# A change to a kernel

A Trainium2 kernel in raw Bass. Each change is traced through the code before it is run; then its result is given, and at the end why.

## The inputs

From the reference program:

~~~python
kernel_name = 'mk_adj_preln_d2_adj_r2_57a03e'
_drawn_inputs = setup_inputs
def setup_inputs(seed: int=0):
    np.random.seed(seed)
    _w = jnp.asarray
    def _rec_inputs():
        import jax
        import jax.numpy as jnp
        _gk = jax.random.key(seed)
        x = -0.0002928 + 1 * jax.random.normal(jax.random.fold_in(_gk, 1), (8192, 256), jnp.float32)
        _a = jax.random.bernoulli(jax.random.fold_in(_gk, 2), 0.00195312, (8192, 8192))
        _a = jnp.logical_or(_a, jnp.swapaxes(_a, -1, -2))
        _a = jnp.logical_or(_a, jnp.eye(8192, dtype=bool))
        _af = _a.astype(jnp.float32)
        _af = _af * jax.random.uniform(jax.random.fold_in(_gk, 3), (8192, 8192), jnp.float32, 0.05, 5.41998)
        adj = _af
        return (x, adj)
    x, adj = _rec_inputs()
    def _L0_gnn_setup():
        import jax, jax.numpy as jnp
        import numpy as np
        N = 4096
        D = 256
        EPS = 1e-12
        key = jax.random.key(seed)
        k1, k2 = jax.random.split(key)
        cur = jax.random.normal(k1, (N, D), dtype=jnp.float32)
        incidence_m = jax.random.normal(k2, (N, N), dtype=jnp.float32)
        return {'cur': cur, 'incidence_m': incidence_m}
    _L0_gnn_all = _L0_gnn_setup()
    _L0_gnn_in = {k: v for k, v in _L0_gnn_all.items() if k in ()}
    del _L0_gnn_all
    def _L1_gnn_setup():
        import jax, jax.numpy as jnp
        import numpy as np
        N = 8192
        D_IN = 256
        D_OUT = 256
        AVG_DEG = 32.0
        key = jax.random.key(seed)
        k1, k2, k3, k4 = jax.random.split(key, 4)
        p = AVG_DEG / N
        adjacency = (jax.random.uniform(k1, (N, N)) < p).astype(jnp.float32)
        adjacency = jnp.maximum(adjacency, adjacency.T)
        node_degree = jnp.sum(adjacency, axis=1, keepdims=True) + 1.0
        x = jax.random.normal(k2, (N, D_IN), dtype=jnp.float32)
        W = jax.random.normal(k3, (D_IN, D_OUT), dtype=jnp.float32) * (1.0 / np.sqrt(D_IN))
        b = jax.random.normal(k4, (D_OUT,), dtype=jnp.float32) * 0.01
        return {'x': x, 'adjacency': adjacency, 'node_degree': node_degree, 'W': W, 'b': b}
    _L1_gnn_all = _L1_gnn_setup()
    _L1_gnn_in = {k: v for k, v in _L1_gnn_all.items() if k in ('W', 'b')}
    del _L1_gnn_all
    return {'x': x, 'adj': adj, 'L1_gnn_W': _L1_gnn_in['W'], 'L1_gnn_b': _L1_gnn_in['b']}
def setup_inputs(seed=0):
    import zlib
    import numpy as np
    out = dict(_drawn_inputs(seed))
    spreads = {}
    factors = {'L1_gnn_b': 8.0}
    for name, (base, spread) in spreads.items():
        noise = np.random.default_rng([zlib.crc32(name.encode()), seed]).standard_normal(out[name].shape)
        drawn = base * np.exp(spread * noise) if base else spread * noise
        out[name] = jnp.asarray(drawn.astype(out[name].dtype))
    for name, factor in factors.items():
        out[name] = (out[name] * factor).astype(out[name].dtype)
    return out
~~~

## The kernel

This version passes the check below.

~~~python
import concourse.bass as bass
from concourse import mybir
from contextlib import ExitStack
def gnn_two_layer_kernel(
    nc: bass.Bass,
    x: bass.AP,
    adj_t: bass.AP,
    w: bass.AP,
    b: bass.AP,
    out: bass.AP,
):
    fp32, fp16, u32 = mybir.dt.float32, mybir.dt.float16, mybir.dt.uint32
    ALU = mybir.AluOpType
    ACT = mybir.ActivationFunctionType
    AX = mybir.AxisListType
    P = 128
    N, D = x.shape
    UNITS = N // P
    KT = N // P
    CHUNKS = 4
    SUBS = 8
    KPC, KPS = KT // CHUNKS, KT // SUBS
    CW, SW = KPC * P, KPS * P
    RAW = 2 * CHUNKS
    RING = 4
    MASKED = (0, 3, 6)
    ADDED = tuple(s for s in range(SUBS) if s not in MASKED)
    NA = len(ADDED)
    AHEAD = SUBS + 2
    COUNT = AHEAD + 3
    GX = KT // SUBS
    HS = 2048.0
    LN_EPS, NORM_EPS = 1e-5, 1e-12
    ONE = 2 * D
    HALF = UNITS // 2
    x_tiles = x.rearrange("(t p) d -> t p d", p=P)
    x_groups = x.rearrange("(g t p) d -> g p t d", p=P, t=GX)
    adj_rows = adj_t.rearrange("u c p f -> (u c p) f")
    x1_dram = nc.dram_tensor("x1_dram", [N, D], fp32, kind="Internal").ap()
    g_dram = nc.dram_tensor("g_dram", [N, 2 * D], fp16, kind="Internal").ap()
    g_chunks = g_dram.rearrange("(c t p) d -> c p t d", p=P, t=KPC)
    ctx = ExitStack()
    with ctx:
        def sb(name, shape, dt):
            return ctx.enter_context(nc.sbuf_tensor(name, shape, dt))
        def pb(name):
            return ctx.enter_context(nc.psum_tensor(name, [P, 512], fp32))
        def sem(name):
            return ctx.enter_context(nc.semaphore(name))
        H = sb("H", [P, KT, 2 * D + 2], fp16)
        raw = sb("raw", [P, RAW, CW], fp32)
        a_hi = sb("a_hi", [P, RING, SW], fp16)
        a_lo = sb("a_lo", [P, RING, SW], fp16)
        pos_keep = sb("pos_keep", [P, 2, len(MASKED), SW], fp16)
        pos_tmp = sb("pos_tmp", [P, 2, SW], fp16)
        nz_tmp = sb("nz_tmp", [P, 2, SW], fp16)
        abs_tmp = sb("abs_tmp", [P, SW], fp32)
        inc = sb("inc", [P, 2, SW], fp32)
        r_row = sb("r_row", [P, 2, P], fp32)
        asum = sb("asum", [P, 2, SUBS + 1], fp32)
        amax = sb("amax", [P, 2, SUBS + 1], fp32)
        am = sb("am", [P, 1], fp32)
        am1 = sb("am1", [P, 1], fp32)
        ebits = sb("ebits", [P, 1], u32)
        scale = sb("scale", [P, UNITS], fp32)
        sc_now = sb("sc_now", [P, 2], fp32)
        un_now = sb("un_now", [P, 2], fp32)
        stats = sb("stats", [P, GX, 6], fp32)
        mv = sb("mv", [P, GX, 2], fp32)
        nt = sb("nt", [P, GX], fp32)
        sd = sb("sd", [P, GX], fp32)
        nw = sb("nw", [P, GX], fp32)
        rs = sb("rs", [P, 2, GX], fp32)
        nb = sb("nb", [P, 2, GX], fp32)
        cnt = sb("cnt", [P, 2], fp32)
        cnt_sq = sb("cnt_sq", [P, 2], fp32)
        cnt_r0 = sb("cnt_r0", [P, 2], fp32)
        cnt_n = sb("cnt_n", [P, 2], fp32)
        cnt_r = sb("cnt_r", [P, 2, 2], fp32)
        diag = sb("diag", [P, P], fp32)
        deg_r = sb("deg_r", [P, 1], fp32)
        agg_t = sb("agg_t", [P, UNITS], fp32)
        self_t = sb("self_t", [P, UNITS], fp32)
        mean_t = sb("mean_t", [P, UNITS], fp32)
        rstd_t = sb("rstd_t", [P, UNITS], fp32)
        rden = sb("rden", [P, 1], fp32)
        st1 = sb("st1", [P, 6], fp32)
        mark = sb("mark", [P, 1], fp32)
        mv1 = sb("mv1", [P, 2], fp32)
        ve = sb("ve", [P, 1], fp32)
        ve_s = sb("ve_s", [P, 1], fp32)
        ve_r = sb("ve_r", [P, 1], fp32)
        ve_n = sb("ve_n", [P, 1], fp32)
        rs_g = sb("rs_g", [P, 1], fp32)
        unit_row = sb("unit_row", [P, 2, 2], fp16)
        ones_f = sb("ones_f", [P, P], fp32)
        ident = sb("ident", [P, P], fp32)
        xz = sb("xz", [P, max(3 * GX, 20) * D], fp32)
        xg = xz[:, 0:2 * GX * D].rearrange("p (b t d) -> p b t d", b=2, d=D)
        zt = xz[:, 2 * GX * D:3 * GX * D].rearrange("p (t d) -> p t d", d=D)
        taken = [0]
        def take(words):
            taken[0] += words
            return xz[:, taken[0] - words:taken[0]]
        x_in = take(2 * D).rearrange("p (b d) -> p b d", b=2)
        x1_o = take(2 * D).rearrange("p (b d) -> p b d", b=2)
        g_o = take(2 * D).bitcast(fp16).rearrange("p (b d) -> p b d", b=2)
        agg = take(D + 2)
        num = take(D + 2)
        z1 = take(D)
        hc = take(D)
        pooled = take(D)
        pooled_t = take(D)
        y = take(D)
        w_sb = take(D // P * D).rearrange("p (c d) -> p c d", d=D)
        b_sb = take(D)
        ps_a = [pb("ps_a0"), pb("ps_a1")]
        ps_m = [pb("ps_m0"), pb("ps_m1")]
        ps_c = [pb("ps_c0"), pb("ps_c1")]
        ps_r = pb("ps_r")
        ps_t, ps_o = ps_m
        raw_in = [sem(f"raw_in{i}") for i in range(RAW)]
        xg_in = [sem("xg_in0"), sem("xg_in1")]
        x_in_got = [sem("x_in_got0"), sem("x_in_got1")]
        x1_st = [sem("x1_st0"), sem("x1_st1")]
        g_st = [sem("g_st0"), sem("g_st1")]
        g_in = [sem(f"g_in{i}") for i in range(CHUNKS)]
        w_in = sem("w_in")
        ident0 = sem("ident0")
        const_set = sem("const_set")
        ones_h = sem("ones_h")
        ln_step = sem("ln_step")
        ln_var = sem("ln_var")
        ln_sd = sem("ln_sd")
        ln_rs = sem("ln_rs")
        z_done = sem("z_done")
        h_hi = sem("h_hi")
        h_done = sem("h_done")
        abs_done = sem("abs_done")
        nz_done = sem("nz_done")
        pos_done = sem("pos_done")
        counted = sem("counted")
        amax_done = sem("amax_done")
        sc_step = sem("sc_step")
        scale_done = sem("scale_done")
        cnt_done = sem("cnt_done")
        cnt_root = sem("cnt_root")
        cnt_step = sem("cnt_step")
        diag_done = sem("diag_done")
        r_mat = sem("r_mat")
        r_row_done = sem("r_row_done")
        half_done = sem("half_done")
        inc_done = sem("inc_done")
        hi_done = sem("hi_done")
        lo_done = sem("lo_done")
        sub_done = sem("sub_done")
        agg_done = sem("agg_done")
        num_done = sem("num_done")
        ep_step = sem("ep_step")
        x1_done = sem("x1_done")
        ve_done = sem("ve_done")
        ve_root = sem("ve_root")
        g_done = sem("g_done")
        own1 = sem("own1")
        pool_done = sem("pool_done")
        tp_done = sem("tp_done")
        tc_done = sem("tc_done")
        o_done = sem("o_done")
        y_done = sem("y_done")
        res_done = sem("res_done")
        block = ctx.enter_context(nc.Block())
        def is_zero(v):
            return isinstance(v, int) and v == 0
        def sub_at(par, s):
            return raw[:, CHUNKS * par + s // 2, (s % 2) * SW:(s % 2 + 1) * SW]
        def pos_at(par, s):
            return pos_keep[:, par, MASKED.index(s), :] if s in MASKED else pos_tmp[:, s % 2, :]
        def fills(u, par):
            return (u - par) // 2 + 1 if isinstance(u, int) else u
        @block.sync
        def _(sp):
            def load_chunk(v, j, src_unit, par, first=False):
                if not first:
                    sp.wait_ge(lo_done, SUBS * (v - 2) + 2 * j + 2)
                row = (src_unit * CHUNKS + j) * P
                sp.dma_start(raw[:, CHUNKS * par + j, :], adj_rows[bass.ds(row, P), :])\
                    .then_inc(raw_in[CHUNKS * par + j], 16)
            def load_xg(g):
                if g >= 2:
                    sp.wait_ge(z_done, GX * (g - 1))
                sp.dma_start(xg[:, g % 2, :, :], x_groups[g]).then_inc(xg_in[g % 2], 16)
            load_xg(0)
            for j in range(CHUNKS):
                load_chunk(0, j, 0, 0, first=True)
            load_xg(1)
            for j in range(CHUNKS):
                load_chunk(1, j, 1, 1, first=True)
            for g in range(2, SUBS):
                load_xg(g)
            def store0(u, par):
                sp.wait_ge(x1_done, u + 1)
                sp.dma_start(x1_dram[bass.ds(u * P, P), :], x1_o[:, par, :]).then_inc(x1_st[par], 16)
                sp.wait_ge(g_done, u + 1)
                sp.dma_start(g_dram[bass.ds(u * P, P), :], g_o[:, par, :]).then_inc(g_st[par], 16)
            def step0(u, par, first=False, wrap=False, last=False):
                for j in range(CHUNKS):
                    load_chunk(u + 2, j, u + 2 - UNITS if wrap else u + 2, par)
                if first:
                    sp.wait_ge(h_done, KT)
                    sp.dma_start(x_in[:, 0, :], x_tiles[0]).then_inc(x_in_got[0], 16)
                    sp.dma_start(w_sb[:, :, :], w.rearrange("(c p) n -> p c n", p=P)).then_inc(w_in, 16)
                    sp.dma_start(b_sb[:, :], b.partition_broadcast(P)).then_inc(w_in, 16)
                else:
                    store0(u - 1, 1 - par)
                if not last:
                    sp.dma_start(x_in[:, 1 - par, :], x[bass.ds((u + 1) * P, P), :])\
                        .then_inc(x_in_got[1 - par], 16)
            step0(0, 0, first=True)
            with nc.sync.Fori(0, HALF - 2) as i:
                step0(2 * i + 1, 1)
                step0(2 * i + 2, 0)
            step0(UNITS - 3, 1)
            step0(UNITS - 2, 0, wrap=True)
            step0(UNITS - 1, 1, wrap=True, last=True)
            for c in range(CHUNKS):
                if c == CHUNKS - 1:
                    store0(UNITS - 1, 1)
                sp.wait_ge(sub_done, SUBS * (UNITS - 1) + 2 * c + 2)
                for par in range(2):
                    sp.wait_ge(g_st[par], 16 * (KPC * (c + 1) // 2))
                sp.dma_start(H[:, c * KPC:(c + 1) * KPC, 0:2 * D], g_chunks[c]).then_inc(g_in[c], 16)
            for par in range(2):
                sp.wait_ge(x1_st[par], 16 * HALF)
                sp.dma_start(x_in[:, par, :], x1_dram[par * P:(par + 1) * P, :]).then_inc(x_in_got[par], 16)
            def store1(u, par):
                sp.wait_ge(res_done, u + 1)
                sp.dma_start(out[bass.ds(u * P, P), :], x1_o[:, par, :]).then_inc(x1_st[par], 16)
            def step1(u, par, first=False, more=True, last=False):
                if more:
                    for j in range(CHUNKS):
                        load_chunk(UNITS + u + 2, j, u + 2, par)
                if not first:
                    store1(u - 1, 1 - par)
                    if not last:
                        sp.dma_start(x_in[:, 1 - par, :], x1_dram[bass.ds((u + 1) * P, P), :])\
                            .then_inc(x_in_got[1 - par], 16)
            step1(0, 0, first=True)
            with nc.sync.Fori(0, HALF - 2) as i:
                step1(2 * i + 1, 1)
                step1(2 * i + 2, 0)
            step1(UNITS - 3, 1)
            step1(UNITS - 2, 0, more=False)
            step1(UNITS - 1, 1, more=False, last=True)
            store1(UNITS - 1, 1)
            for par in range(2):
                sp.wait_ge(x1_st[par], 16 * UNITS)
                sp.wait_ge(g_st[par], 16 * HALF)
        @block.gpsimd
        def _(pool):
            nc.gpsimd.memset(ident[:, :], 0.0).then_inc(ident0, 1)
            nc.gpsimd.memset(asum[:, :, SUBS:SUBS + 1], 1.0).then_inc(ident0, 1)
            nc.gpsimd.memset(unit_row[:, :, :], 0.0).then_inc(ident0, 1)
            nc.gpsimd.memset(ones_f[:, :], 1.0).then_inc(const_set, 1)
            nc.gpsimd.memset(H[:, :, ONE:ONE + 1], HS).then_inc(ones_h, 1)
            pool.wait_ge(ident0, 3)
            nc.gpsimd.memset(unit_row[:, 0, 0:1], 1.0).then_inc(const_set, 1)
            nc.gpsimd.memset(unit_row[:, 1, 1:2], 1.0).then_inc(const_set, 1)
            nc.gpsimd.affine_select(out=ident[:, :], in_=ident[:, :], compare_op=ALU.not_equal, fill=1.0,
                                    base=0, pattern=[[-1, P]], channel_multiplier=1).then_inc(const_set, 1)
            for u in range(UNITS):
                pool.wait_ge(abs_done, SUBS * (u + 1))
                nc.gpsimd.partition_all_reduce(amax[:, u % 2, :], asum[:, u % 2, :], P,
                                               bass.bass_isa.ReduceOp.max).then_inc(amax_done, 1)
        @block.scalar
        def _(act):
            def look(m, par, s, uses, first=False):
                if s % 2 == 0:
                    act.wait_ge(raw_in[CHUNKS * par + s // 2], 16 * uses)
                if not is_zero(m):
                    act.wait_ge(nz_done, m)
                nc.scalar.activation(abs_tmp[:, :], sub_at(par, s), ACT.Abs,
                                     accum_out=asum[:, par, s:s + 1]).then_inc(abs_done, 1)
                act.wait_ge(abs_done, m + 1)
                if not first:
                    act.wait_ge(counted, m - 1)
                nc.scalar.activation(nz_tmp[:, s % 2, :], abs_tmp[:, :], ACT.Sign).then_inc(nz_done, 1)
            def split_hi(v, par, s, src, free=True):
                if free:
                    act.wait_ge(sub_done, SUBS * v + s - RING + 1)
                nc.scalar.activation(a_hi[:, s % RING, :], src, ACT.Copy,
                                     scale=sc_now[:, par:par + 1]).then_inc(hi_done, 1)
            def roots(u):
                act.wait_ge(cnt_done, u + 1)
                nc.scalar.activation(cnt_sq[:, :], cnt[:, :], ACT.Sqrt).then_inc(cnt_root, 1)
            def ln_root(g):
                act.wait_ge(ln_var, g + 1)
                nc.scalar.activation(sd[:, :], nt[:, :], ACT.Sqrt).then_inc(ln_sd, 1)
            def features(g, t0, t1):
                act.wait_ge(ln_rs, 2 * (g + 1))
                for t in range(t0, t1 + 1):
                    n = g * GX + t
                    if t < t1:
                        if n >= GX:
                            act.wait_ge(h_done, n - GX + 1)
                        nc.scalar.activation(zt[:, t, :], xg[:, g % 2, t, :], ACT.Identity,
                                             bias=nb[:, g % 2, t:t + 1], scale=rs[:, g % 2, t:t + 1])\
                            .then_inc(z_done, 1)
                    if t > t0:
                        act.wait_ge(z_done, n)
                        nc.scalar.activation(H[:, n - 1, D:2 * D], zt[:, t - 1, :], ACT.Relu).then_inc(h_hi, 1)
            def epilogue0(u, par):
                act.wait_ge(sub_done, SUBS * (u + 1))
                if not is_zero(u):
                    act.wait_ge(num_done, u)
                nc.scalar.activation(agg[:, 0:D + 1], ps_a[par][:, 0:D + 1], ACT.Copy,
                                     scale=un_now[:, par:par + 1]).then_inc(agg_done, 1)
            def ve_roots(u):
                act.wait_ge(ve_done, u + 1)
                nc.scalar.activation(ve_s[:, :], ve[:, :], ACT.Sqrt).then_inc(ve_root, 1)
            def step0(u, par, half, first=False, ahead=SUBS):
                for s in range(SUBS):
                    if first:
                        mid = (GX + 1) // 2
                        features(s, 0, mid)
                        if s < SUBS - 1:
                            ln_root(s + 1)
                        if mid < GX:
                            features(s, mid, GX)
                    if s < ahead:
                        over = (s + AHEAD) // SUBS
                        look(SUBS * u + s + AHEAD, (par + over) % 2, (s + AHEAD) % SUBS,
                             half + (par + over) // 2 + 1)
                    if s == 5 and not first:
                        ve_roots(u - 1)
                    if s == 6 and ahead:
                        roots(u + 1)
                    if s == 0:
                        act.wait_ge(scale_done, u + 1)
                    if s in ADDED:
                        act.wait_ge(inc_done, NA * u + ADDED.index(s) + 1)
                        src = inc[:, s % 2, :]
                    else:
                        src = sub_at(par, s)
                    split_hi(u, par, s, src, free=not (first and s < RING))
                    if s == 0:
                        act.wait_ge(r_mat, u + 1)
                        nc.scalar.activation(r_row[:, par, :], ps_r[:, 0:P], ACT.Copy).then_inc(r_row_done, 1)
                    if s == RING - 1 and not first:
                        epilogue0(u - 1, 1 - par)
            for m in range(AHEAD):
                look(m, m // SUBS, m % SUBS, 1, first=m < 2)
            roots(0)
            ln_root(0)
            step0(0, 0, 0, first=True)
            step0(1, 1, 0)
            step0(2, 0, 1)
            with nc.scalar.Fori(1, HALF - 2) as i:
                step0(2 * i + 1, 1, i)
                step0(2 * i + 2, 0, i + 1)
            step0(UNITS - 3, 1, HALF - 2)
            step0(UNITS - 2, 0, HALF - 1, ahead=2 * SUBS - AHEAD)
            step0(UNITS - 1, 1, HALF - 1, ahead=0)
            def turn(u):
                act.wait_ge(tp_done, u + 1)
                if not is_zero(u):
                    act.wait_ge(o_done, u)
                nc.scalar.activation(pooled_t[:, :], ps_t[:, 0:D], ACT.Copy).then_inc(tc_done, 1)
            def step1(u, par, uses, first=False):
                act.wait_ge(scale_done, UNITS + u + 1)
                for s in range(SUBS):
                    if s % 2 == 0:
                        act.wait_ge(raw_in[CHUNKS * par + s // 2], 16 * uses)
                    split_hi(UNITS + u, par, s, sub_at(par, s))
                    if s == RING - 1 and first:
                        epilogue0(UNITS - 1, 1)
                        ve_roots(UNITS - 1)
                    if s == SUBS - 2 and not first:
                        turn(u - 1)
            step1(0, 0, HALF + 1, first=True)
            step1(1, 1, HALF + 1)
            step1(2, 0, HALF + 2)
            with nc.scalar.Fori(1, HALF - 1) as i:
                step1(2 * i + 1, 1, HALF + i + 1)
                step1(2 * i + 2, 0, HALF + i + 2)
            step1(UNITS - 1, 1, UNITS)
            turn(UNITS - 1)
        @block.vector
        def _(dve):
            def link(ins, step_sem, count):
                ins.then_inc(step_sem, 1)
                dve.wait_ge(step_sem, count)
            def ln_stats(g):
                dve.wait_ge(xg_in[g % 2], 16 * (g // 2 + 1))
                for t in range(GX):
                    last = nc.vector.bn_stats(stats[:, t, :], xg[:, g % 2, t, :])
                link(last, ln_step, 6 * g + 1)
                for t in range(GX):
                    last = nc.vector.bn_aggr(mv[:, t, :], stats[:, t, :])
                link(last, ln_step, 6 * g + 2)
                nc.vector.tensor_scalar(nt[:, :], mv[:, :, 1], LN_EPS, None, ALU.add).then_inc(ln_var, 1)
            def ln_factors(g, part):
                r, n = rs[:, g % 2, :], nw[:, :]
                base = 6 * g + 2
                if part == 0:
                    dve.wait_ge(ln_sd, g + 1)
                    nc.vector.reciprocal(r, sd[:, :]).then_inc(ln_step, 1)
                if part == 1:
                    dve.wait_ge(ln_step, base + 1)
                    nc.vector.tensor_tensor(n, nt[:, :], r, ALU.mult).then_inc(ln_step, 1)
                if part == 2:
                    dve.wait_ge(ln_step, base + 2)
                    nc.vector.tensor_tensor(n, n, r, ALU.mult).then_inc(ln_step, 1)
                if part == 3:
                    dve.wait_ge(ln_step, base + 3)
                    nc.vector.tensor_scalar(n, n, -0.5 * HS, 1.5 * HS, ALU.mult, ALU.add).then_inc(ln_step, 1)
                if part == 4:
                    dve.wait_ge(ln_step, base + 4)
                    nc.vector.tensor_tensor(r, r, n, ALU.mult).then_inc(ln_rs, 1)
                if part == 5:
                    dve.wait_ge(ln_rs, 2 * g + 1)
                    nc.vector.scalar_tensor_tensor(out=nb[:, g % 2, :], in0=mv[:, :, 0], scalar=-1.0, in1=r,
                                                   op0=ALU.mult, op1=ALU.mult).then_inc(ln_rs, 1)
            def features_lo(g):
                for t in range(max(GX, 6)):
                    if t < GX:
                        n = g * GX + t
                        dve.wait_ge(h_hi, n + 1)
                        nc.vector.scalar_tensor_tensor(out=H[:, n, 0:D], in0=zt[:, t, :], scalar=0.0,
                                                       in1=H[:, n, D:2 * D], op0=ALU.max, op1=ALU.subtract)\
                            .then_inc(h_done, 1)
                    if t < 6 and g < SUBS - 1:
                        ln_factors(g + 1, t)
            def mask(m, par, s, uses, first=False):
                if s % 2 == 0:
                    dve.wait_ge(raw_in[CHUNKS * par + s // 2], 16 * uses)
                if s in ADDED and not first:
                    dve.wait_ge(counted, m - 1)
                nc.vector.tensor_scalar(pos_at(par, s), sub_at(par, s), 0.0, None, ALU.is_gt)\
                    .then_inc(pos_done, 1)
            def find_scale(u, par, part):
                base = 2 * u
                if part == 0:
                    dve.wait_ge(amax_done, u + 1)
                    nc.vector.reduce_max(am[:, :], amax[:, par, :], AX.X).then_inc(sc_step, 1)
                if part == 1:
                    dve.wait_ge(sc_step, base + 1)
                    nc.vector.tensor_scalar(ebits[:, :], am[:, :].bitcast(u32), 0x7F800000, None,
                                            ALU.bitwise_and).then_inc(sc_step, 1)
                if part == 2:
                    dve.wait_ge(sc_step, base + 2)
                    nc.vector.tensor_scalar(un_now[:, par:par + 1].bitcast(u32), ebits[:, :],
                                            -float(13 << 23), None, ALU.add)
                    nc.vector.tensor_scalar(sc_now[:, par:par + 1].bitcast(u32), ebits[:, :], -1.0,
                                            float(267 << 23), ALU.mult, ALU.add).then_inc(scale_done, 1)
            def take_counts(u, par):
                dve.wait_ge(counted, SUBS * (u + 1))
                nc.vector.tensor_copy(cnt[:, 0:1], ps_c[par][:, 0:1])
                nc.vector.tensor_scalar(cnt[:, 1:2], ps_c[par][:, 1:2], 1.0, None, ALU.max)\
                    .then_inc(cnt_done, 1)
            def find_rows(u, par, part):
                base = 7 * u
                r0, n, r = cnt_r0[:, :], cnt_n[:, :], cnt_r[:, par, :]
                if part == 0:
                    dve.wait_ge(cnt_root, u + 1)
                    nc.vector.tensor_scalar(n, cnt_sq[:, :], NORM_EPS, None, ALU.max).then_inc(cnt_step, 1)
                if part == 1:
                    dve.wait_ge(cnt_step, base + 1)
                    nc.vector.reciprocal(r0, n).then_inc(cnt_step, 1)
                if part == 2:
                    dve.wait_ge(cnt_step, base + 2)
                    dve.wait_ge(cnt_done, u + 1)
                    for c in range(2):
                        nc.vector.scalar_tensor_tensor(out=n[:, c:c + 1], in0=r0[:, c:c + 1],
                                                       scalar=cnt[:, c:c + 1], in1=r0[:, c:c + 1],
                                                       op0=ALU.mult, op1=ALU.mult).then_inc(cnt_step, 1)
                if part == 3:
                    dve.wait_ge(cnt_step, base + 4)
                    nc.vector.tensor_scalar(n, n, -0.5, 1.5, ALU.mult, ALU.add).then_inc(cnt_step, 1)
                if part == 4:
                    dve.wait_ge(cnt_step, base + 5)
                    nc.vector.tensor_tensor(r, r0, n, ALU.mult).then_inc(cnt_step, 1)
                if part == 5:
                    dve.wait_ge(cnt_step, base + 6)
                    nc.vector.tensor_scalar(diag[:, :], ident[:, :], r[:, 0:1], None, ALU.mult)\
                        .then_inc(diag_done, 1)
                    nc.vector.tensor_scalar(deg_r[:, :], r[:, 1:2], r[:, 1:2], None, ALU.mult)\
                        .then_inc(cnt_step, 1)
                if part == 6:
                    dve.wait_ge(cnt_step, base + 7)
                    dve.wait_ge(scale_done, u + 1)
                    nc.vector.tensor_copy(scale[:, bass.ds(u, 1)], sc_now[:, par:par + 1])
                    nc.vector.tensor_scalar(self_t[:, bass.ds(u, 1)], deg_r[:, :], 1.0, None, ALU.add)
                    nc.vector.scalar_tensor_tensor(out=agg_t[:, bass.ds(u, 1)], in0=deg_r[:, :],
                                                   scalar=1.0 / HS, in1=un_now[:, par:par + 1],
                                                   op0=ALU.mult, op1=ALU.mult)
            def split_lo(v, par, s, src):
                dve.wait_ge(hi_done, SUBS * v + s + 1)
                nc.vector.scalar_tensor_tensor(out=a_lo[:, s % RING, :], in0=src,
                                               scalar=sc_now[:, par:par + 1], in1=a_hi[:, s % RING, :],
                                               op0=ALU.mult, op1=ALU.subtract).then_inc(lo_done, 1)
            def split_lo0(u, par, s):
                split_lo(u, par, s, inc[:, s % 2, :] if s in ADDED else sub_at(par, s))
            EP = 9
            def epilogue0(u, par, uses, part):
                base = EP * u
                again = not (isinstance(uses, int) and uses == 1)
                x1 = x1_o[:, par, :]
                if part == 0:
                    dve.wait_ge(sub_done, SUBS * (u + 1))
                    dve.wait_ge(agg_done, u + 1)
                    nc.vector.scalar_tensor_tensor(out=num[:, 0:D + 1], in0=ps_m[par][:, 0:D + 1],
                                                   scalar=cnt_r[:, par, 0:1], in1=agg[:, 0:D + 1],
                                                   op0=ALU.mult, op1=ALU.add).then_inc(num_done, 1)
                if part == 1:
                    dve.wait_ge(num_done, u + 1)
                    nc.vector.reciprocal(rden[:, :], num[:, D:D + 1]).then_inc(ep_step, 1)
                if part == 2:
                    dve.wait_ge(ep_step, base + 1)
                    dve.wait_ge(x_in_got[par], 16 * uses)
                    if again:
                        dve.wait_ge(x1_st[par], 16 * (uses - 1))
                    nc.vector.scalar_tensor_tensor(out=x1, in0=num[:, 0:D], scalar=rden[:, :],
                                                   in1=x_in[:, par, :], op0=ALU.mult, op1=ALU.add)\
                        .then_inc(x1_done, 1)
                if part == 3:
                    dve.wait_ge(x1_done, u + 1)
                    nc.vector.bn_stats(st1[:, :], x1).then_inc(ep_step, 1)
                if part == 4:
                    dve.wait_ge(ep_step, base + 2)
                    nc.vector.tensor_copy(mark[:, :], rden[:, :])
                    nc.vector.bn_aggr(mv1[:, :], st1[:, :]).then_inc(ep_step, 1)
                if part == 5:
                    dve.wait_ge(ep_step, base + 3)
                    nc.vector.tensor_scalar(ve[:, :], mv1[:, 1:2], LN_EPS, None, ALU.add).then_inc(ve_done, 1)
                    nc.vector.tensor_copy(mean_t[:, bass.ds(u, 1)], mv1[:, 0:1])
                if part == 6:
                    dve.wait_ge(ve_root, u + 1)
                    nc.vector.reciprocal(ve_r[:, :], ve_s[:, :]).then_inc(ep_step, 1)
                if part == 7:
                    dve.wait_ge(ep_step, base + 4)
                    nc.vector.scalar_tensor_tensor(out=ve_n[:, :], in0=ve[:, :], scalar=ve_r[:, :],
                                                   in1=ve_r[:, :], op0=ALU.mult, op1=ALU.mult)\
                        .then_inc(ep_step, 1)
                if part == 8:
                    dve.wait_ge(ep_step, base + 5)
                    nc.vector.tensor_scalar(ve_n[:, :], ve_n[:, :], -0.5, 1.5, ALU.mult, ALU.add)\
                        .then_inc(ep_step, 1)
                if part == 9:
                    dve.wait_ge(ep_step, base + 6)
                    nc.vector.tensor_tensor(rstd_t[:, bass.ds(u, 1)], ve_r[:, :], ve_n[:, :], ALU.mult)
                    nc.vector.scalar_tensor_tensor(out=rs_g[:, :], in0=ve_r[:, :], scalar=HS, in1=ve_n[:, :],
                                                   op0=ALU.mult, op1=ALU.mult).then_inc(ep_step, 1)
                if part == 10:
                    dve.wait_ge(ep_step, base + 7)
                    nc.vector.tensor_scalar(z1, x1, mv1[:, 0:1], rs_g[:, :], ALU.subtract, ALU.mult)\
                        .then_inc(ep_step, 1)
                if part == 11:
                    dve.wait_ge(ep_step, base + 8)
                    if again:
                        dve.wait_ge(g_st[par], 16 * (uses - 1))
                    nc.vector.tensor_scalar(g_o[:, par, D:2 * D], z1, 0.0, None, ALU.max)\
                        .then_inc(ep_step, 1)
                if part == 12:
                    dve.wait_ge(ep_step, base + 9)
                    nc.vector.scalar_tensor_tensor(out=g_o[:, par, 0:D], in0=z1, scalar=0.0,
                                                   in1=g_o[:, par, D:2 * D], op0=ALU.max, op1=ALU.subtract)\
                        .then_inc(g_done, 1)
            EPILOGUE_AT = {(3, 3): 0, (4, 0): 1, (4, 1): 2, (4, 2): 3, (4, 3): 4, (5, 0): 5, (5, 3): 6,
                           (6, 1): 7, (6, 3): 8, (7, 0): 9, (7, 1): 10, (7, 2): 11, (7, 3): 12}
            SCALE_AT = {(6, 3): 0, (7, 0): 1, (7, 1): 2}
            ROWS_AT = {(7, 0): 0, (7, 1): 1, (7, 2): 2, (7, 3): 3}
            ROWS_THEN = {(0, 1): 4, (0, 3): 5, (1, 0): 6}
            def step0(u, par, half, first=False, ahead=SUBS):
                def between(s, place):
                    if (s, place) in EPILOGUE_AT and not first:
                        epilogue0(u - 1, 1 - par, half + par, EPILOGUE_AT[s, place])
                    if (s, place) == (6, 1) and ahead:
                        take_counts(u + 1, 1 - par)
                    if (s, place) in SCALE_AT and ahead:
                        find_scale(u + 1, 1 - par, SCALE_AT[s, place])
                    if (s, place) in ROWS_AT and ahead:
                        find_rows(u + 1, 1 - par, ROWS_AT[s, place])
                    if (s, place) in ROWS_THEN and not first:
                        find_rows(u, par, ROWS_THEN[s, place])
                for s in range(SUBS):
                    n = SUBS * u + s
                    if first:
                        if s < SUBS - 1:
                            ln_stats(s + 1)
                        features_lo(s)
                    if s == ADDED[0]:
                        dve.wait_ge(r_row_done, u + 1)
                    if s in ADDED:
                        nth = NA * u + ADDED.index(s) + 1
                        if not (first and s < 3):
                            dve.wait_ge(hi_done, n - 1)
                            dve.wait_ge(lo_done, n - 1)
                        nc.vector.scalar_tensor_tensor(
                            out=inc[:, s % 2, :].rearrange("p (k r) -> p k r", r=P),
                            in0=sub_at(par, s).rearrange("p (k r) -> p k r", r=P), scalar=0.0,
                            in1=r_row[:, par:par + 1, :].to_broadcast([P, KPS, P]),
                            op0=ALU.is_gt, op1=ALU.mult).then_inc(half_done, 1)
                        between(s, 0)
                    if s < ahead:
                        over = (s + AHEAD) // SUBS
                        mask(n + AHEAD, (par + over) % 2, (s + AHEAD) % SUBS, half + (par + over) // 2 + 1)
                    between(s, 1)
                    if s in ADDED:
                        dve.wait_ge(half_done, nth)
                        nc.vector.tensor_tensor(inc[:, s % 2, :], inc[:, s % 2, :], sub_at(par, s),
                                                ALU.add).then_inc(inc_done, 1)
                        between(s, 2)
                    if s > 0:
                        split_lo0(u, par, s - 1)
                    elif not first:
                        split_lo0(u - 1, 1 - par, SUBS - 1)
                    between(s, 3)
            for m in range(AHEAD):
                mask(m, m // SUBS, m % SUBS, 1, first=m < 2)
            dve.wait_ge(const_set, 4)
            take_counts(0, 0)
            for part in range(3):
                find_scale(0, 0, part)
            for part in range(7):
                find_rows(0, 0, part)
            ln_stats(0)
            for part in range(6):
                ln_factors(0, part)
            step0(0, 0, 0, first=True)
            step0(1, 1, 0)
            step0(2, 0, 1)
            with nc.vector.Fori(1, HALF - 2) as i:
                step0(2 * i + 1, 1, i)
                step0(2 * i + 2, 0, i + 1)
            step0(UNITS - 3, 1, HALF - 2)
            step0(UNITS - 2, 0, HALF - 1, ahead=2 * SUBS - AHEAD)
            step0(UNITS - 1, 1, HALF - 1, ahead=0)
            split_lo0(UNITS - 1, 1, SUBS - 1)
            def pool_row(u, par, uses):
                base = 2 * u
                dve.wait_ge(x_in_got[par], 16 * uses)
                link(nc.vector.tensor_scalar(z1, x_in[:, par, :], mean_t[:, bass.ds(u, 1)],
                                             rstd_t[:, bass.ds(u, 1)], ALU.subtract, ALU.mult), own1, base + 1)
                link(nc.vector.tensor_scalar(hc, z1, 0.0, self_t[:, bass.ds(u, 1)], ALU.max, ALU.mult),
                     own1, base + 2)
                dve.wait_ge(sub_done, SUBS * (UNITS + u + 1))
                if not is_zero(u):
                    dve.wait_ge(tp_done, u)
                nc.vector.scalar_tensor_tensor(out=pooled, in0=ps_a[par][:, 0:D],
                                               scalar=agg_t[:, bass.ds(u, 1)], in1=hc,
                                               op0=ALU.mult, op1=ALU.add).then_inc(pool_done, 1)
            def result(u, par, uses):
                dve.wait_ge(o_done, u + 1)
                link(nc.vector.tensor_tensor(y, ps_o[:, 0:D], b_sb, ALU.add), y_done, u + 1)
                dve.wait_ge(x1_st[par], 16 * (uses - 1))
                nc.vector.scalar_tensor_tensor(out=x1_o[:, par, :], in0=y, scalar=0.0, in1=x_in[:, par, :],
                                               op0=ALU.max, op1=ALU.add).then_inc(res_done, 1)
            def step1(u, par, uses, before=None):
                if before is not None:
                    dve.wait_ge(hi_done, SUBS * (UNITS + u - 1))
                link(nc.vector.tensor_copy(sc_now[:, par:par + 1], scale[:, bass.ds(u, 1)]),
                     scale_done, UNITS + u + 1)
                for s in range(SUBS):
                    if s % 2 == 0:
                        dve.wait_ge(raw_in[CHUNKS * par + s // 2], 16 * uses)
                    split_lo(UNITS + u, par, s, sub_at(par, s))
                    if s == RING - 1 and before is None:
                        for part in range(13):
                            epilogue0(UNITS - 1, 1, HALF, part)
                    elif s == RING - 1:
                        pool_row(u - 1, 1 - par, before)
                    if s == SUBS - 2 and before is not None:
                        result(u - 1, 1 - par, before)
            dve.wait_ge(w_in, 32)
            step1(0, 0, HALF + 1)
            step1(1, 1, HALF + 1, HALF + 1)
            step1(2, 0, HALF + 2, HALF + 1)
            with nc.vector.Fori(1, HALF - 1) as i:
                step1(2 * i + 1, 1, HALF + i + 1, HALF + i + 1)
                step1(2 * i + 2, 0, HALF + i + 2, HALF + i + 1)
            step1(UNITS - 1, 1, UNITS, UNITS)
            pool_row(UNITS - 1, 1, UNITS)
            result(UNITS - 1, 1, UNITS)
        @block.tensor
        def _(pe):
            pe.wait_ge(ones_h, 1)
            pe.wait_ge(const_set, 4)
            def count(m, par, s):
                pe.wait_ge(pos_done, m + 1)
                pe.wait_ge(nz_done, m + 1)
                for k in range(KPS):
                    nc.tensor.matmul(ps_c[par][:, 0:2], pos_at(par, s)[:, k * P:(k + 1) * P], unit_row[:, 0, :],
                                     start=(s == 0 and k == 0), stop=False)
                    last = nc.tensor.matmul(ps_c[par][:, 0:2], nz_tmp[:, s % 2, k * P:(k + 1) * P],
                                            unit_row[:, 1, :], start=False,
                                            stop=(s == SUBS - 1 and k == KPS - 1))
                last.then_inc(counted, 1)
            def rows_over(u):
                pe.wait_ge(diag_done, u + 1)
                if not is_zero(u):
                    pe.wait_ge(r_row_done, u)
                nc.tensor.matmul(ps_r[:, 0:P], ones_f[:, :], diag[:, :], start=True, stop=True)\
                    .then_inc(r_mat, 1)
            def unit0(u, par, first=False, free=True, ahead=SUBS):
                if free:
                    pe.wait_ge(agg_done, u - 1)
                    pe.wait_ge(num_done, u - 1)
                PA, PM = ps_a[par], ps_m[par]
                for s in range(SUBS):
                    pe.wait_ge(hi_done, SUBS * u + s + 1)
                    pe.wait_ge(lo_done, SUBS * u + s + 1)
                    for k in range(KPS):
                        kt = s * KPS + k
                        if first:
                            pe.wait_ge(h_done, kt + 1)
                        hi = a_hi[:, s % RING, k * P:(k + 1) * P]
                        lo = a_lo[:, s % RING, k * P:(k + 1) * P]
                        h_hi1, h_lo = H[:, kt, D:2 * D + 1], H[:, kt, 0:D]
                        nc.tensor.matmul(PA[:, 0:D + 1], hi, h_hi1, start=(kt == 0), stop=False)
                        nc.tensor.matmul(PA[:, 0:D], hi, h_lo, start=False, stop=False)
                        last = nc.tensor.matmul(PA[:, 0:D + 1], lo, h_hi1, start=False, stop=(kt == KT - 1))
                        if s in MASKED:
                            pos = pos_at(par, s)[:, k * P:(k + 1) * P]
                            end = kt == (MASKED[-1] + 1) * KPS - 1
                            nc.tensor.matmul(PM[:, 0:D + 1], pos, h_hi1, start=(kt == 0), stop=False)
                            last = nc.tensor.matmul(PM[:, 0:D], pos, h_lo, start=False, stop=end)
                    last.then_inc(sub_done, 1)
                    if s < ahead:
                        over = (s + COUNT) // SUBS
                        count(SUBS * u + s + COUNT, (par + over) % 2, (s + COUNT) % SUBS)
                    if s == 5 and ahead:
                        rows_over(u + 1)
            for m in range(COUNT):
                count(m, m // SUBS, m % SUBS)
                if m == SUBS - 1:
                    rows_over(0)
            unit0(0, 0, first=True, free=False)
            unit0(1, 1, free=False)
            with nc.tensor.Fori(1, HALF - 1) as i:
                unit0(2 * i, 0)
                unit0(2 * i + 1, 1)
            unit0(UNITS - 2, 0, ahead=SUBS * 2 - COUNT)
            unit0(UNITS - 1, 1, ahead=0)
            def turn(u):
                pe.wait_ge(pool_done, u + 1)
                for c in range(D // P):
                    last = nc.tensor.transpose(ps_t[:, c * P:(c + 1) * P], pooled[:, c * P:(c + 1) * P], ident[:, :])
                last.then_inc(tp_done, 1)
            def dense(u):
                pe.wait_ge(tc_done, u + 1)
                if not is_zero(u):
                    pe.wait_ge(y_done, u)
                for c in range(D // P):
                    last = nc.tensor.matmul(ps_o[:, 0:D], pooled_t[:, c * P:(c + 1) * P], w_sb[:, c, :],
                                            start=(c == 0), stop=(c == D // P - 1))
                last.then_inc(o_done, 1)
            def unit1(u, par, first=False, free=True):
                if free:
                    pe.wait_ge(pool_done, u - 1)
                PA = ps_a[par]
                for s in range(SUBS):
                    if first and s % 2 == 0:
                        pe.wait_ge(g_in[s // 2], 16)
                    pe.wait_ge(hi_done, SUBS * (UNITS + u) + s + 1)
                    pe.wait_ge(lo_done, SUBS * (UNITS + u) + s + 1)
                    for k in range(KPS):
                        kt = s * KPS + k
                        hi = a_hi[:, s % RING, k * P:(k + 1) * P]
                        lo = a_lo[:, s % RING, k * P:(k + 1) * P]
                        nc.tensor.matmul(PA[:, 0:D], hi, H[:, kt, D:2 * D], start=(kt == 0), stop=False)
                        nc.tensor.matmul(PA[:, 0:D], hi, H[:, kt, 0:D], start=False, stop=False)
                        last = nc.tensor.matmul(PA[:, 0:D], lo, H[:, kt, D:2 * D], start=False,
                                                stop=(kt == KT - 1))
                    last.then_inc(sub_done, 1)
                    if s == 2 and not first:
                        turn(u - 1)
                    if s == RING and not first:
                        dense(u - 1)
            pe.wait_ge(w_in, 32)
            pe.wait_ge(agg_done, UNITS - 1)
            pe.wait_ge(num_done, UNITS - 1)
            unit1(0, 0, first=True, free=False)
            pe.wait_ge(agg_done, UNITS)
            pe.wait_ge(num_done, UNITS)
            unit1(1, 1, free=False)
            with nc.tensor.Fori(1, HALF) as i:
                unit1(2 * i, 0)
                unit1(2 * i + 1, 1)
            turn(UNITS - 1)
            dense(UNITS - 1)
def kernel(x, adj, L1_gnn_W, L1_gnn_b):
    import numpy as np
    import concourse.bacc as bacc
    from concourse.bass_utils import run_bass_kernel_spmd
    P, CHUNKS = 128, 4
    x, adj = np.asarray(x), np.asarray(adj)
    n, d = x.shape
    kt = n // P
    adj_t = np.ascontiguousarray(
        adj.reshape(n // P, P, CHUNKS, kt // CHUNKS, P).transpose(0, 2, 4, 3, 1)
    ).reshape(n // P, CHUNKS, P, kt // CHUNKS * P)
    arrays = {"x_dram": x, "adj_dram": adj_t, "w_dram": np.asarray(L1_gnn_W), "b_dram": np.asarray(L1_gnn_b)}
    nc = bacc.Bacc("TRN2", target_bir_lowering=False, num_devices=1)
    args = [nc.dram_tensor(name, a.shape, mybir.dt.from_np(a.dtype), kind="ExternalInput").ap()
            for name, a in arrays.items()]
    out = nc.dram_tensor("out_dram", (n, d), mybir.dt.float32, kind="ExternalOutput").ap()
    gnn_two_layer_kernel(nc, *args, out)
    r = run_bass_kernel_spmd(nc, [arrays], core_ids=[0])
    return r.results[0]["out_dram"]
~~~

## The check

Each version is built for the chip and then run in the instruction-level simulator with its race detector on. The run must end, and the outputs must be finite and agree with the reference within bounds. A version can fail by a data race, a semaphore race, a deadlock, NaN or inf, wrong values, a read of memory that it has not written, or a refusal by the build. The simulator fills memory that was never written with NaN and refuses most reads of bytes that still belong to an earlier tile.

## Change 1, to the kernel above

~~~diff
--- before.py
+++ after.py
@@ -23,7 +23,7 @@
     CW, SW = KPC * P, KPS * P
     RAW = 2 * CHUNKS
     RING = 4
-    MASKED = (0, 3, 6)
+    MASKED = (0, 2, 4, 6)
     ADDED = tuple(s for s in range(SUBS) if s not in MASKED)
     NA = len(ADDED)
     AHEAD = SUBS + 2
@@ -52,10 +52,10 @@
         a_hi = sb("a_hi", [P, RING, SW], fp16)
         a_lo = sb("a_lo", [P, RING, SW], fp16)
         pos_keep = sb("pos_keep", [P, 2, len(MASKED), SW], fp16)
-        pos_tmp = sb("pos_tmp", [P, 2, SW], fp16)
+        pos_tmp = sb("pos_tmp", [P, SW], fp16)
         nz_tmp = sb("nz_tmp", [P, 2, SW], fp16)
         abs_tmp = sb("abs_tmp", [P, SW], fp32)
-        inc = sb("inc", [P, 2, SW], fp32)
+        inc = sb("inc", [P, SW], fp32)
         r_row = sb("r_row", [P, 2, P], fp32)
         asum = sb("asum", [P, 2, SUBS + 1], fp32)
         amax = sb("amax", [P, 2, SUBS + 1], fp32)
@@ -174,7 +174,7 @@
         def sub_at(par, s):
             return raw[:, CHUNKS * par + s // 2, (s % 2) * SW:(s % 2 + 1) * SW]
         def pos_at(par, s):
-            return pos_keep[:, par, MASKED.index(s), :] if s in MASKED else pos_tmp[:, s % 2, :]
+            return pos_keep[:, par, MASKED.index(s), :] if s in MASKED else pos_tmp[:, :]
         def fills(u, par):
             return (u - par) // 2 + 1 if isinstance(u, int) else u
         @block.sync
@@ -338,7 +338,7 @@
                         act.wait_ge(scale_done, u + 1)
                     if s in ADDED:
                         act.wait_ge(inc_done, NA * u + ADDED.index(s) + 1)
-                        src = inc[:, s % 2, :]
+                        src = inc[:, :]
                     else:
                         src = sub_at(par, s)
                     split_hi(u, par, s, src, free=not (first and s < RING))
@@ -499,7 +499,7 @@
                                                scalar=sc_now[:, par:par + 1], in1=a_hi[:, s % RING, :],
                                                op0=ALU.mult, op1=ALU.subtract).then_inc(lo_done, 1)
             def split_lo0(u, par, s):
-                split_lo(u, par, s, inc[:, s % 2, :] if s in ADDED else sub_at(par, s))
+                split_lo(u, par, s, inc[:, :] if s in ADDED else sub_at(par, s))
             EP = 9
             def epilogue0(u, par, uses, part):
                 base = EP * u
@@ -565,8 +565,8 @@
                     nc.vector.scalar_tensor_tensor(out=g_o[:, par, 0:D], in0=z1, scalar=0.0,
                                                    in1=g_o[:, par, D:2 * D], op0=ALU.max, op1=ALU.subtract)\
                         .then_inc(g_done, 1)
-            EPILOGUE_AT = {(3, 3): 0, (4, 0): 1, (4, 1): 2, (4, 2): 3, (4, 3): 4, (5, 0): 5, (5, 3): 6,
-                           (6, 1): 7, (6, 3): 8, (7, 0): 9, (7, 1): 10, (7, 2): 11, (7, 3): 12}
+            EPILOGUE_AT = {(3, 3): 0, (4, 1): 1, (4, 3): 2, (5, 0): 3, (5, 1): 4, (5, 2): 5, (6, 1): 6,
+                           (6, 3): 7, (7, 0): 8, (7, 1): 9, (7, 2): 10, (7, 3): 11}
             SCALE_AT = {(6, 3): 0, (7, 0): 1, (7, 1): 2}
             ROWS_AT = {(7, 0): 0, (7, 1): 1, (7, 2): 2, (7, 3): 3}
             ROWS_THEN = {(0, 1): 4, (0, 3): 5, (1, 0): 6}
@@ -574,6 +574,8 @@
                 def between(s, place):
                     if (s, place) in EPILOGUE_AT and not first:
                         epilogue0(u - 1, 1 - par, half + par, EPILOGUE_AT[s, place])
+                        if EPILOGUE_AT[s, place] == 11:
+                            epilogue0(u - 1, 1 - par, half + par, 12)
                     if (s, place) == (6, 1) and ahead:
                         take_counts(u + 1, 1 - par)
                     if (s, place) in SCALE_AT and ahead:
@@ -596,7 +598,7 @@
                             dve.wait_ge(hi_done, n - 1)
                             dve.wait_ge(lo_done, n - 1)
                         nc.vector.scalar_tensor_tensor(
-                            out=inc[:, s % 2, :].rearrange("p (k r) -> p k r", r=P),
+                            out=inc[:, :].rearrange("p (k r) -> p k r", r=P),
                             in0=sub_at(par, s).rearrange("p (k r) -> p k r", r=P), scalar=0.0,
                             in1=r_row[:, par:par + 1, :].to_broadcast([P, KPS, P]),
                             op0=ALU.is_gt, op1=ALU.mult).then_inc(half_done, 1)
@@ -607,7 +609,7 @@
                     between(s, 1)
                     if s in ADDED:
                         dve.wait_ge(half_done, nth)
-                        nc.vector.tensor_tensor(inc[:, s % 2, :], inc[:, s % 2, :], sub_at(par, s),
+                        nc.vector.tensor_tensor(inc[:, :], inc[:, :], sub_at(par, s),
                                                 ALU.add).then_inc(inc_done, 1)
                         between(s, 2)
                     if s > 0:
~~~

### Trace

1. The diff, hunk by hunk.
   - `MASKED` becomes (0, 2, 4, 6). `ADDED` becomes (1, 3, 5, 7) and `NA` goes from 5 to 4. `pos_keep` gets 4 slots per parity.
   - `pos_tmp` and `inc` each lose their two-slot dimension.
   - `pos_at`, `split_lo0`, the ACT source, the `half_done` writer and the `inc_done` writer address the single buffers.
   - `EPILOGUE_AT` is re-laid: parts 1 to 11 get new places, and part 12 runs directly after part 11.

2. Space. `SW` = 8*128 = 1024. `pos_keep` grows by 2*1024*2 = 4096 bytes per partition, `pos_tmp` shrinks by 2048 and `inc` by 4096. The net is 2048 bytes less.

3. Can `mask` overwrite the single `pos_tmp` while TensorE still counts from it? Users are now odd m only, so the previous user of m is m-2. `if s in ADDED and not first: dve.wait_ge(counted, m - 1)` needs counts 0..m-2 finished, since count(m-2) raises `counted` to m-1. For m=3 that is counted >= 2, which covers count(1). For m=9 it is 8, which covers count(7). m=1 is the first use. Across a unit edge, s=7 then s=1 is again a distance of two. The wait is exact.

4. Is `inc` free when the next half is written? At n = 8u+s with s odd the previous tenant is n-2. `dve.wait_ge(hi_done, n - 1)` and `dve.wait_ge(lo_done, n - 1)` cover ACT's read and DVE's read of n-2.
   - n=1: skipped by `not (first and s < 3)`, and it is the first write. n=3 waits for 2 and 2, covering sub 1.
   - n=8u+1 waits for 8u, covering sub 7 of the unit before. Its `split_lo0(u - 1, 1 - par, SUBS - 1)` is issued at iteration 0, ahead of the wait.
   - `split_lo0(u, par, s - 1)` for an odd sub runs in the following even iteration, where no half is written. The final one follows the last step.
   The in-place add waits `half_done` >= nth, with nth = 4u+index+1; ACT's `inc_done` wait uses the same formula. Four halves per unit are issued, so the counts match.

5. Are the new `pos_keep` slots (s = 2, 4) protected from overwrite while unit u's PM matmuls read them? Slot (par, s') is rewritten by mask 8(u+2)+s', issued at n = 8u+s'+6. By then iteration n-1 has issued `split_lo` for n-2, which waited `hi_done` >= n-1. ACT's `split_hi` of n-2 waited `sub_done` >= (n-2)-4+1 = n-5 = 8u+s'+1, which is sub s' complete, PM matmuls included.
   - s'=0, u=0: n=6, hi(4) waits sub_done >= 1. s'=2: n=8, hi(6) waits 3. s'=4: n=10, hi(8) waits 5.
   The count reads of that slot precede sub s' on TensorE, whose matmuls, by the Trainium skill's TensorE page, start and complete in program order. Closed with no margin to spare, but complete.

6. PM accumulation. Bank `ps_m[par]` starts at kt=0 since 0 is in `MASKED`, and `end = kt == (6+1)*8 - 1` = 55 lies in sub 6. Each masked sub contributes pos into PM, multiplied later by `cnt_r`, and raw values through hi/lo; each added sub contributes pos*r_row + raw through `inc`. The sum over all 64 k-tiles is unchanged by the division, so values agree.

7. Are all schedule keys reachable? `between(s, 0)` and `between(s, 2)` are called only for odd s now. New epilogue keys: (3,3), (4,1), (4,3), (5,0), (5,1), (5,2), (6,1), (6,3), (7,0), (7,1), (7,2), (7,3). Even s uses only places 1 and 3. `SCALE_AT` uses (6,3), (7,0), (7,1). `ROWS_AT` uses (7,0..3), and `ROWS_THEN` (0,1), (0,3), (1,0). `take_counts` is at (6,1). All fire, and epilogue parts 0..11 come in order, then 12. `EP` = 9 increments of `ep_step` still hold: parts 1, 3, 4, 6, 7, 8, 9, 10, 11.

8. Does running part 12 right after part 11 expose a read-after-write? Part 12 begins `dve.wait_ge(ep_step, base + 9)`, the increment of part 11. The Trainium skill's VectorE page says a semaphore removes the stale read of a same-engine read-after-write; this is one. Parts 5 and 6: `ve` reaches ACT by `ve_done`, and `ve_s` returns by `ve_root`.

9. Does a moved part deadlock ACT? ACT at s=5 runs `ve_roots(u - 1)` before hi(5), waiting for part 5, now at (5,2).
   - DVE before (5,2) waits `hi_done` >= 8u+4, satisfied by hi(3), and `counted` >= 8u+14 for mask 8u+15. count(8u+13) is issued after sub 8u, with its nz from ACT iteration 8u+3 and pos from DVE iteration 8u+3.
   - Nothing there needs hi(5), so `ve_done` arrives. Part 6 at (6,1) waits `ve_root`, issued by ACT before hi(5).
   - At s=6 ACT's `roots(u + 1)` waits for `take_counts` at (6,1), which follows part 6. It needs `counted` >= 8u+16; count(8u+15) follows sub 8u+2. Free.

10. Part 0 at (3,3) waits `agg_done` >= u. ACT issues that after hi(3), and s=3 is now added, so hi(3) waits `inc_done`. The add of s=3 comes before place 3 in the same iteration. The agg also waits `sub_done` >= 8u, whose lo(7) was issued at iteration 0. No cycle.

11. TensorE's `rows_over(u + 1)` after sub 5 waits for the diagonal from DVE at (0,3) of unit u+1. DVE gets there with hi(8u+7), needing `sub_done` >= 8u+4, and mask 8u+17 needing `counted` >= 8u+16. Mask 8u+18 (s=2) now has no `counted` wait. Count 8u+18, issued before `rows_over`, needs that mask and ACT's look 8u+18, which needs `counted` >= 8u+17 from count(8u+16) after sub 8u+3. Satisfied.

12. Start-up. Masks 0..9: mask 9 waits `counted` >= 8, and TensorE finishes count(7) before `rows_over(0)` blocks on `diag_done`. DVE then runs `find_rows(0)`. In unit 0, masks 11 and 13 need counted 10 and 12, from the initial 13 counts, with nz from ACT's looks. Mask 15 needs 14: count(13) after sub 0, which needs lo(0) of iteration 1.

13. Stores. Part 2 at (4,3) waits `x_in_got` and `x1_st`, both issued by SP in earlier steps. `g_done` comes at (7,3), and SP's `store0(u - 1)` follows loads that wait `lo_done` >= 8u+8, later than (7,3). Raw loads still wait until the last reader is done: lo of sub 2j+1 comes after the hi, mask and add reads and after lo of sub 2j. The last unit's epilogue in `step1` runs all 13 parts by number.

14. `r_row[par]` is rewritten by ACT two units later. Its last reader is the half of s=7, still an added sub, which ACT's `inc_done` wait for s=7 orders.

15. Weighing. Legality is unchanged: same instructions, dtypes and memories. The riskiest new accesses are the single `inc` rewrite, closed by `dve.wait_ge(hi_done, n - 1)` with `dve.wait_ge(lo_done, n - 1)`, and slots 2 and 4 of `pos_keep`, closed by `act.wait_ge(sub_done, SUBS * v + s - RING + 1)` through `hi_done`. No fault was found, so the forecast is a pass.

Verdict before the run: it passes the check (chance of passing: 94 in 100).

### Result

The version passed the check.

## Why change 1 passed

A near version was refused by the build:

~~~text
AssertionError: ran out of SBUF while allocating tensor xz (dt.float32[128, 6144]); need 24576B, have 23072B (base=206272, top=229344)
  line 809, in kernel: gnn_two_layer_kernel(nc, *args, out)
  line 98, in gnn_two_layer_kernel: xz = sb("xz", [P, max(3 * GX, 20) * D], fp32)
  line 45, in sb: return ctx.enter_context(nc.sbuf_tensor(name, shape, dt))
~~~

From that version to this one (the hunks that bear on the fault; 4 others are left out):

~~~diff
--- before.py
+++ after.py
@@ -53,8 +53,8 @@
         a_lo = sb("a_lo", [P, RING, SW], fp16)
         pos_keep = sb("pos_keep", [P, 2, len(MASKED), SW], fp16)
-        pos_tmp = sb("pos_tmp", [P, 2, SW], fp16)
+        pos_tmp = sb("pos_tmp", [P, SW], fp16)
         nz_tmp = sb("nz_tmp", [P, 2, SW], fp16)
         abs_tmp = sb("abs_tmp", [P, SW], fp32)
-        inc = sb("inc", [P, 2, SW], fp32)
+        inc = sb("inc", [P, SW], fp32)
         r_row = sb("r_row", [P, 2, P], fp32)
         asum = sb("asum", [P, 2, SUBS + 1], fp32)
@@ -175,5 +175,5 @@
             return raw[:, CHUNKS * par + s // 2, (s % 2) * SW:(s % 2 + 1) * SW]
         def pos_at(par, s):
-            return pos_keep[:, par, MASKED.index(s), :] if s in MASKED else pos_tmp[:, s // 2 % 2, :]
+            return pos_keep[:, par, MASKED.index(s), :] if s in MASKED else pos_tmp[:, :]
         def fills(u, par):
             return (u - par) // 2 + 1 if isinstance(u, int) else u
@@ -435,5 +435,5 @@
                     dve.wait_ge(raw_in[CHUNKS * par + s // 2], 16 * uses)
                 if s in ADDED and not first:
-                    dve.wait_ge(counted, m - 3)
+                    dve.wait_ge(counted, m - 1)
                 nc.vector.tensor_scalar(pos_at(par, s), sub_at(par, s), 0.0, None, ALU.is_gt)\
                     .then_inc(pos_done, 1)
@@ -595,9 +595,9 @@
                     if s in ADDED:
                         nth = NA * u + ADDED.index(s) + 1
-                        if not (first and s < 5):
-                            dve.wait_ge(hi_done, n - 3)
-                            dve.wait_ge(lo_done, n - 3)
+                        if not (first and s < 3):
+                            dve.wait_ge(hi_done, n - 1)
+                            dve.wait_ge(lo_done, n - 1)
                         nc.vector.scalar_tensor_tensor(
-                            out=inc[:, s // 2 % 2, :].rearrange("p (k r) -> p k r", r=P),
+                            out=inc[:, :].rearrange("p (k r) -> p k r", r=P),
                             in0=sub_at(par, s).rearrange("p (k r) -> p k r", r=P), scalar=0.0,
                             in1=r_row[:, par:par + 1, :].to_broadcast([P, KPS, P]),
~~~

The change adds a fourth slot per parity to `pos_keep`, which is 2 * 1024 * 2 = 4096 bytes per partition. It pays for this by cutting `pos_tmp` by 2048 and `inc` by 4096.

The near version kept both pairs. Its message says `xz` needs 24576B with 23072B left, 1504 short. Dropping 6144 bytes leaves room for `xz` with 4640 to spare. The lines that prevent the refusal are `pos_tmp = sb("pos_tmp", [P, SW], fp16)` and `inc = sb("inc", [P, SW], fp32)`. The space limit comes from the message.

Single buffers are safe only if each rewrite waits for the tenant two positions back. `MASKED = (0, 2, 4, 6)` leaves only odd subs as tenants, across unit edges too. `dve.wait_ge(counted, m - 1)` therefore covers count(m-2), and `hi_done` and `lo_done` at n - 1 cover both readers of `inc`. The near version's m - 3 and n - 3 belonged to two slots, four positions apart.

The new `pos_keep` slots are rewritten at n = 8u+s'+6. By then DVE has waited for hi(n-2), which itself waited `sub_done` >= n-5 = 8u+s'+1, so the PM matmuls of that sub are complete.

The run ended without a race or deadlock, as these counts require.

The trace in hindsight. The forecast was right. Steps 3, 4 and 5 decided it, with step 2 for space.

Step 2 gave only the net change, 4096 - 2048 - 4096 = -2048 bytes. That suffices because the starting kernel fits, and the near version's message agrees: the starting kernel had 2592 bytes to spare, so 4096 more would miss by 1504.

The pass settles in the simulator the deadlock doubts of steps 9 to 12 and the new places of the epilogue parts. It settles nothing about a chip, which was not run.

To carry over. When a double buffer is cut to one slot to pay for a larger one, add up the bytes and check that the rewrite waits reach the previous tenant under the new set of users, across unit edges as well.
